# A change to a kernel

A Trainium2 kernel in raw Bass. Each change is traced through the code before it is run; then its result is given, and at the end why.

## The inputs

The reference program's inputs, by name, type and shape:

~~~text
L0_attn_x: float32 [1, 2048, 128]
L0_attn_Wq: float32 [128, 1024]
L0_attn_bq: float32 [1024]
L0_attn_Wk: float32 [128, 1024]
L0_attn_bk: float32 [1024]
L0_attn_Wv: float32 [128, 1024]
L0_attn_bv: float32 [1024]
L0_attn_Wo: float32 [1024, 128]
L0_attn_bo: float32 [128]
L0_ffn_ln1_w: float32 [128]
L0_ffn_ln2_w: float32 [128]
L0_ffn_Wq: float32 [128, 128]
L0_ffn_bq: float32 [128]
L0_ffn_Wk: float32 [128, 32]
L0_ffn_bk: float32 [32]
L0_ffn_Wv: float32 [128, 32]
L0_ffn_bv: float32 [32]
L0_ffn_qn_w: float32 [8]
L0_ffn_kn_w: float32 [8]
L0_ffn_Wg: float32 [8, 8]
L0_ffn_bg: float32 [8]
L0_ffn_Wo: float32 [128, 128]
L0_ffn_bo: float32 [128]
L0_ffn_Wr: float32 [128, 8]
L0_ffn_br: float32 [8]
L0_ffn_W1: float32 [8, 128, 512]
L0_ffn_b1: float32 [8, 512]
L0_ffn_W2: float32 [8, 256, 128]
L0_ffn_b2: float32 [8, 128]
L1_attn_norm_w: float32 [128]
L1_attn_in_proj_w: float32 [772, 128]
L1_attn_conv_w: float32 [256, 4]
L1_attn_conv_b: float32 [256]
L1_attn_A_log: float32 [4]
L1_attn_D: float32 [4]
L1_attn_dt_bias: float32 [4]
L1_attn_out_proj_w: float32 [128, 256]
L1_ffn_w1_w: float32 [512, 128]
L1_ffn_w1_s: float32 [512]
L1_ffn_w2_w: float32 [512, 128]
L1_ffn_w2_s: float32 [512]
L1_ffn_h1_w: float32 [512, 512]
L1_ffn_h1_s: float32 [512]
L1_ffn_h2_w: float32 [512, 512]
L1_ffn_h2_s: float32 [512]
L1_ffn_w3_w: float32 [128, 512]
L1_ffn_w3_s: float32 [128]
~~~

## The kernel

This version passes the check below. Parts that the changes do not touch are left out, as marked.

~~~python
from contextlib import ExitStack
import numpy as np
import concourse.bass as bass
import concourse.mybir as mybir
F32 = mybir.dt.float32
F32R = mybir.dt.float32r
I32, U32 = mybir.dt.int32, mybir.dt.uint32
BF16 = mybir.dt.bfloat16
ALU = mybir.AluOpType
ACT = mybir.ActivationFunctionType
X_AXIS = mybir.AxisListType.X
P = 128
T = 2048
D = 128
NT = T // P
TB = 512
NB = T // TB
TPB = TB // P
# ... lines 19 to 25 left out
E, HID = 8, 256
# ... lines 27 to 34 left out
SLOTS = NT + E - 1
GROUP = 4
NG = -(-SLOTS // GROUP)
# ... lines 38 to 41 left out
        self.eng, self.sem, self.n = eng, sem, 0
# ... lines 43 to 60 left out
def build(nc, io, out):
    ctx = ExitStack()
    with ctx:
        def sb(name, cols, dt=F32, rows=P):
            return ctx.enter_context(nc.sbuf_tensor(name, [rows, cols], dt))
        def sem(name):
            return ctx.enter_context(nc.semaphore(name))
        res = sb("res", NT * D)[:, :].rearrange("p (i d) -> p i d", i=NT)
        sizes = (("xn", NT * D), ("xnT", T), ("row", 1024), ("r1", 14400), ("r2", 20480), ("r3", 10080))
        smalls = [("consts", 2 * P + 2 * NT * 4, F32), ("small", 512, F32),
                  ("stats", NT * 6, F32)]
        consts, small, stats = (sb(*a) for a in smalls)
# ... lines 73 to 78 left out
        ident = consts[:, 0:P]
        tri = consts[:, P:2 * P]
        cosT = consts[:, 2 * P:2 * P + 4 * NT].rearrange("p (i f) -> p i f", i=NT)
        sinT = consts[:, 2 * P + 4 * NT:2 * P + 8 * NT].rearrange("p (i f) -> p i f", i=NT)
# ... lines 83 to 182 left out
        ysb = r3[:, 0:SLOTS * D].rearrange("p (t d) -> p t d", t=SLOTS)
# ... lines 184 to 194 left out
        hs_ = r2[:, 10240:10240 + SLOTS * D].rearrange("p (t d) -> p t d", t=SLOTS)
        xsh, xsl = r1r[:, 8192:8192 + SLOTS * D], r1r[:, 11136:11136 + SLOTS * D]
# ... lines 197 to 247 left out
        cum_parts = consts[:, 2 * P:3 * P]
# ... lines 249 to 262 left out
        ps = ctx.enter_context(nc.psum_tensor("ps", [P, 8, 512], F32))
        vw_rows = nc.dram_tensor("summary_value_rows", (HEADS * NC, D), F32, kind="Internal").ap()
        hbuf = nc.dram_tensor("rows_by_expert", (SLOTS * P, D), F32, kind="Internal").ap()
        b1_rows = nc.dram_tensor("bias_rows", (E, 2 * HID), F32, kind="Internal").ap()
        ybuf = nc.dram_tensor("expert_rows", (SLOTS * P, D), F32, kind="Internal").ap()
# ... lines 268 to 281 left out
        s_qkvc = sem("qkv_copied")
        s_ssq = sem("square_sums")
        s_qksd = sem("qk_root")
        s_pad = sem("zeros_written")
        s_xnTc = sem("xnT_copied")
        s_sel = sem("row_selector_ready")
        s_sq = sem("squared")
        s_split = sem("block_splits_ready")
        s_ksplit = sem("key_splits_ready")
        s_kt = sem("first_keys_transposed")
        s_kc = sem("transposed_keys_copied")
        s_sqt = sem("first_query_stacks_filled")
        s_sqc = sem("first_query_stacks_copied")
        s_skt = sem("first_key_stacks_spread")
        s_skc = sem("first_key_stacks_copied_by_act")
        s_krep = sem("key_rows_spread_by_dma")
        s_vp = sem("values_ready")
        s_summ = sem("chunk_means_ready")
        s_kbd = sem("summary_kv_placed")
        s_vwr = sem("summary_values_in_dram")
        s_vws = sem("summary_values_compact")
        s_msk = sem("diagonals_masked")
        s_og = sem("gated")
        s_wsm = sem("gate_and_router_weights_scaled")
        s_h2 = sem("h2_ready")
        s_rden = sem("sums_inverted")
        s_mf = sem("shared_bank_filled")
        s_mr = sem("shared_bank_read")
        s_sub = sem("summary_shifted")
        s_ex = sem("summary_exponentials")
        s_pr = sem("summary_probabilities")
        s_qk = sem("score_pairs")
        s_exp = sem("exponentials")
        s_pv = sem("value_products")
        s_accc = sem("attention_block_copied")
        s_sd2 = sem("x_mid_root")
        s_moew = sem("expert_weights_loaded")
        s_biasw = sem("expert_biases_loaded")
        s_blank = sem("blank_tile")
        s_blanked = sem("slot_rows_blanked")
        s_whi = sem("expert_weights_high")
        s_wsp = sem("expert_weights_split")
        s_bsp = sem("expert_biases_split")
        s_cnt = sem("expert_counts_in_partition")
        s_cnts = sem("expert_counts_summed")
        s_slot = sem("slots_ready")
        s_exp_t = sem("tile_experts_ready")
        s_scat = sem("rows_scattered")
        s_hs = [sem(f"slot_rows_loaded{g}") for g in range(NG // 2)]
        s_xsT = sem("slot_rows_transposed")
        s_xsh = sem("slot_rows_high")
        s_xsl = sem("slot_rows_split")
        s_up = sem("expert_up_products")
        s_sg = sem("expert_sigmoids")
        s_moea = sem("expert_activations")
        s_amT = sem("expert_activations_transposed")
        s_amh = sem("expert_activations_high")
        s_aml = sem("expert_activations_split")
        s_dn = sem("expert_down_products")
        s_yev = sem("expert_rows_copied")
        s_yb = sem("expert_rows_stored")
        s_yg = [sem(f"token_rows_gathered{q}") for q in range(NB)]
        s_l1w = sem("layer1_weights_loaded")
        s_xn2 = sem("xn1_ready")
        s_xs = sem("xs_ready")
        s_inp = sem("in_proj_scaled")
        s_pj = sem("ssm_projected")
        s_pja = sem("ssm_projections_read_by_act")
        s_pjv = sem("ssm_projections_read_by_dve")
        s_xth = sem("convolution_tanh")
        s_diag = sem("taps_as_diagonals_and_rows_scaled")
        s_taprow = sem("taps_on_all_partitions")
        s_tap = sem("tap_weights_ready")
        s_inh = sem("in_proj_and_taps_high")
        s_xsTh = sem("xs_T_high")
        s_xnTh = sem("xn1_T_high")
        s_cvr = sem("convolutions_read")
        s_z2 = sem("z_gates_ready")
        s_dta = sem("dt_for_act")
        s_dtb = sem("dt_from_act")
        s_av = sem("decay_rates_ready")
        s_cumr = sem("cumulative_decay_rows_ready")
        s_cstep = sem("chunk_dve_steps")
        s_c1 = sem("chunk_products")
        s_cd = sem("chunk_decay_difference")
        s_ce = sem("chunk_exponentials")
        s_cm = sem("chunk_operands_from_pool")
        s_cx = sem("chunk_operands_from_dve")
        s_cy = sem("chunk_outputs")
        s_cg = sem("chunk_gated")
        s_ch = sem("chunk_state_ready")
        s_co = sem("chunk_projected")
        s_ca = sem("chunk_added")
# ... lines 375 to 413 left out
        FIRST = {(a, qb): of_round(2 * a, qb)[0] for a, qb in PAIRED}
        LAST = {(a, qb): of_round(2 * a + 1, qb)[-1] for a, qb in PAIRED}
        KEYS_AT = [next(k for k in of_round(0, qb) if BLOCKS[k][3] or BLOCKS[k][2] == TPB * qb) for qb in range(NB)]
        END = [of_round(NKV - 1, qb)[-1] for qb in range(NB)]
        DIAG = [k for k, (g, qb, kt, _) in enumerate(BLOCKS) if kt >= TPB * qb]
        SHARED = 7
        CHAIN = (("OT", 1, 0), ("GATE", 1, 2), ("WO", 2, 3), ("XT", 1, 2), ("LOGITS", 1, 2))
        CHAIN_FROM = (64, 88, 118, 0)
        ASKED = sorted(
            [(at + 2 * n, 2, "QKV", (b, n), None, 0) for b, at in ((2, 15), (3, 20)) for n in range(2)]
            + [(at, 1, "KEYS", b, None, 0) for b, at in ((1, 5), (2, 34.5), (3, 62))]
            + [(3 * g - 3, 2, "QUERIES", (0, g), None, 0) for g in range(1, NKV)]
            + [(at, 2, "QUERIES", (b, g), ("KEYS", b), 1) for b, steps in
               ((1, (13, 17, 22, 25)), (2, (34.6, 44, 58, 66)), (3, (82, 92, 107, 123))) for g, at in enumerate(steps)]
            + [(36, 4, "KV", 0, ("KEYS", 2), 0), (35, 6, "GMAT", 0, ("KV", 0), 1), (41, 6, "G0", 0, ("KV", 0), 1),
               (48, 4, "VW", 0, ("KV", 0), 1)]
            + [(LAST[r] + LAG + 1, 2, "ATT", r, None, 0) for r in PAIRED]
            + [(54 + 6 * u, 1, "SCORE", u, ("TRANSPOSE", u - 2) if u > 1 else ("VW", 0), 1) for u in range(NT)]
            + [(54 + 6 * u, 1, "TRANSPOSE", u, ("SCORE", u), 4) for u in range(NT)]
            + [(54 + 6 * u, 1, "OUTPUT", u, ("TRANSPOSE", u), 1) for u in range(NT)]
            + [(at, parts, what, b, (CHAIN[n - 1][0], b) if n else ("ATT", (1, b)), gap)
               for b, at in enumerate(CHAIN_FROM) for n, (what, parts, gap) in enumerate(CHAIN)],
            key=lambda e: e[0])
        REST = {"GATE": 2}
        AUX, ended, at = [], {}, 0
        while len(AUX) < len(ASKED):
            ready = [e for e in ASKED if e[2:4] not in ended and e[0] <= at
                     and (e[4] is None or e[4] in ended and ended[e[4]] + e[5] <= at)]
            if ready:
                _, parts, what, which, _, _ = ready[0]
                AUX.append((range(at, at + parts), what, which))
                ended[what, which] = at + parts - 1
                at += parts + REST.get(what, 0)
            else:
                at += 1
        NAUX = len(AUX)
        AUX_AT = {}
        for n, (steps, what, which) in enumerate(AUX):
            for part, at in enumerate(steps):
                AUX_AT.setdefault(at, []).append((n, what, which, part, len(steps)))
        aux_index = {(what, which): n for n, (_, what, which) in enumerate(AUX)}
# ... lines 455 to 460 stand in the diff
                  (w1f[:, 2048:4096], w1h[:, 2048:4096], w1l[:, 2048:4096])]
        def early(b):
            return [(what, b) for what in ("D0", "D1", "C", "B")]
        def late(b):
            return [(what, b) for what in ("z0", "z1", "c0", "c1")]
        PROJ = ([("XS", 0)] + early(0) + late(0)[:2] + [("XS", 1)] + late(0)[2:3] + early(1) + [("XS", 2)] + late(0)[3:]
                + early(2) + [("XS", 3)] + late(1)[:2] + early(3) + late(1)[2:] + [("T", 0)] + late(2) + [("T", 1)]
                + late(3) + [("T", 2), ("T", 3), ("A", 0)])
        EARLY = [u for u in PROJ if u[0] not in ("z0", "z1", "c0", "c1")]
        READ_BY_ACT = [u for u in EARLY if u[0] in ("D0", "D1", "C", "B")]
        READ_BY_DVE = [u for u in EARLY if u not in READ_BY_ACT]
        def proj_bank(what, b):
            return EARLY.index((what, b)) % 4 if (what, b) in EARLY else 4 + ("z0", "z1", "c0", "c1").index(what)
        def proj_done(what, b):
            return PROJ.index((what, b)) + 1
        def act_read(what, b):
            return READ_BY_ACT.index((what, b)) + 1
        def dve_read(what, b):
            return READ_BY_DVE.index((what, b)) + 1
        def summ_chunks(m):
            return (m + 1) * NC // NB
        def summ_tile(u):
            return u // TPB, u % TPB
        SLOT = lambda b, o: 2 * FO * b + o
        NCH = NT
        FFN_PE = [("UP", 0, o) for o in range(FO)]
        for b in range(NB):
            FFN_PE += [("MID1", b, o) for o in range(FO)]
            for o in range(FO):
                FFN_PE += [("MID2", b, o)] + ([("UP", b + 1, o)] if b < NB - 1 else [])
            FFN_PE += [("DOWN", b, 0)]
        FFN_BANKS, holder, turn = {}, {}, 0
        for unit in FFN_PE:
            FFN_BANKS[unit] = []
            for part in range(2 if unit[0] == "UP" else 1):
                bank = 4 + turn % 4
                FFN_BANKS[unit].append((bank, holder.get(bank)))
                holder[bank] = unit + (part,)
                turn += 1
        def ffn_bank(what, b, o, part=0):
            return FFN_BANKS[what, b, o][part][0]
        def group_tiles(g):
            return range(GROUP * g, min(GROUP * g + GROUP, SLOTS))
# ... lines 504 to 510 left out
        def _(sp):
# ... lines 512 to 516 left out
            sp.dma_start(consts[:, :], io["consts"]).then_inc(s_const, 16)
# ... lines 518 to 549 left out
            sp.dma_start(hbuf.rearrange("(t p) d -> p t d", p=P), along(blank, SLOTS)).then_inc(s_blanked, 16)
# ... lines 551 to 554 left out
            sp.wait_ge(s_mr, aux_index["VW", 0] + 1)
# ... lines 556 to 572 left out
            sp.wait_ge(s_mr, aux_index["QUERIES", (NB - 1, NKV - 1)] + 1)
            sp.dma_start(w1, io["f_W1"].rearrange("e p f -> p e f")).then_inc(s_moew, 16)
            sp.wait_ge(s_mr, aux_index["SCORE", NT - 1] + 1)
# ... lines 576 to 590 left out
            sp.wait_ge(s_scat, 16 * NT)
            for g in range(0, NG, 2):
# ... lines 593 to 595 left out
            for g in range(NG):
                n = len(group_tiles(g))
                sp.wait_ge(s_yev, GROUP * g + n)
                sp.dma_start(ybuf[P * GROUP * g:P * (GROUP * g + n), :].rearrange("(t p) d -> p t d", p=P),
                             ysb[:, GROUP * g:GROUP * g + n, :]).then_inc(s_yb, 16)
            for b in range(NB):
                sp.wait_ge(s_fin, b + 1)
                sp.dma_start(out[TB * b:TB * b + TB, :].rearrange("(i p) d -> p i d", p=P),
                             res[:, TPB * b:TPB * b + TPB, :]).then_inc(s_out, 16)
            sp.wait_ge(s_out, 16 * NB)
        @block.gpsimd
        def _(pool):
            step = Steps(pool, s_g)
            pool.memset(blank, 0.0).then_inc(s_blank, 1)
            pool.wait_ge(s_blank, 1)
            pool.memset(wg, 0.0).then_inc(s_pad, 1)
            pool.wait_ge(s_pad, 1)
            step.alone(pool.memset(vp[:, :, :, :], 0.0))
            for g in range(NKV):
                at = (QD + 1) * (g % 2) + QD
                step.mark(pool.memset(vp[:, :, g, at:at + 1], 1.0))
                step.settle()
            pool.sem_inc(s_vp, 1)
            pool.wait_ge(s_const, 16)
            at = slice(0, 32)
            step.alone(pool.tensor_copy(selk[at].rearrange("p (j y) -> p j y", j=REP), along(ident[at, at], REP)))
            pool.sem_inc(s_sel, 1)
            step.alone(pool.memset(kbd[:, :, :, :], 0.0))
            pool.memset(vbd[:, :, :, :], 0.0).then_inc(s_pad, 1)
            pool.wait_ge(s_pad, 2)
            for k in DIAG:
                if k == DIAG[NKV * TPB]:
                    pool.wait_ge(s_wrest, 16 * 23)
                    step.alone(pool.tensor_scalar(wo, wo, 0.5, None, ALU.mult))
                    step.alone(pool.tensor_scalar(bgc, bgc, 0.5, None, ALU.mult))
                    pool.tensor_scalar(wr, wr, ln2, None, ALU.mult).then_inc(s_wsm, 1)
                    pool.wait_ge(s_wsm, 1)
                off = BLOCKS[k][3]
                for n in (2 * k, 2 * k + 1):
                    pool.wait_ge(s_exp, n + 1)
                    blk = probs[:, n % PBUFS, :, off:off + P]
                    pool.tensor_tensor(blk, blk, along(tri, 2), ALU.mult).then_inc(s_msk, 1)
            pool.wait_ge(s_blanked, 16 * 2)
            pool.wait_ge(s_h2, 1)
            pool.wait_ge(s_slot, 1)
            for i in range(NT):
                pool.indirect_dma_start(hbuf, bass.IndirectOffsetOnAxis(ap=slot_u[:, i:i + 1], axis=0),
                                        h2[:, i, :], None).then_inc(s_scat, 16)
            pool.wait_ge(s_yb, 16 * NG)
            for i in range(NT):
                pool.indirect_dma_start(tg[:, i, :], None, ybuf,
                                        bass.IndirectOffsetOnAxis(ap=slot_u[:, i:i + 1], axis=0)
                                        ).then_inc(s_yg[i // TPB], 16)
            pool.memset(hst, 0.0).then_inc(s_ch, 1)
            for b in range(NB):
                pool.wait_ge(s_xn2, TPB * (b + 1))
                blk = slice(TPB * b, TPB * b + TPB)
                pool.tensor_tensor(res[:, blk, :], res[:, blk, :], xn[:, blk, :], ALU.add).then_inc(s_xnd, 1)
            pool.wait_ge(s_xnd, NB)
            pool.wait_ge(s_z2, 2 * NB)
            pool.wait_ge(s_pja, len(READ_BY_ACT))
            pool.wait_ge(s_av, 1)
            for i in range(NCH):
                b = i % 2
                if i >= 2:
                    pool.wait_ge(s_cy, i - 1)
                pool.wait_ge(s_ce, 2 * i + 1)
                pool.wait_ge(s_cx, 2 * i + 1)
                pool.tensor_tensor(mm[:, b], ed[:, b], along(gm[:, b, :], NH), ALU.mult).then_inc(s_cm, 1)
                pool.wait_ge(s_ce, 2 * i + 2)
                pool.tensor_tensor(cs[:, b], ec[:, b], along(CT[:, P * i:P * i + P], NH), ALU.mult
                                   ).then_inc(s_cm, 1)
        @block.scalar
        def _(act):
            step = Steps(act, s_a)
            def block_roots(b):
                at = slice(TPB * b, TPB * b + TPB)
                act.wait_ge(s_var, 2 * b + 1)
                act.activation(sd[:, at], mv[:, at, 1], ACT.Sqrt, bias=LN_EPS).then_inc(s_sd, 1)
                act.wait_ge(s_var, 2 * b + 2)
                act.activation(sd2[:, at], ms[:, at], ACT.Sqrt, bias=RMS_EPS).then_inc(s_sd, 1)
            def features_copied(b):
                act.wait_ge(s_xnT, b + 1)
                act.activation(xnT[:, b * TB:b * TB + TB], ps[:, b, :], ACT.Copy).then_inc(s_xnTc, 1)
            def squared(b):
                act.wait_ge(s_qkvc, TPB * (b + 1))
                act.activation(sq_first, qkv[:, b, :, 0:160], ACT.Square).then_inc(s_sq, 1)
            block_roots(0)
            block_roots(1)
            features_copied(0)
            block_roots(2)
            features_copied(1)
            squared(0)
            features_copied(2)
            act.wait_ge(s_ssq, 1)
            squared(1)
            block_roots(3)
# ... lines 693 to 702 left out
            for k in range(LAST_STEP + 1):
# ... lines 704 to 721 left out
                if k in TANH_AT:
                    act.wait_ge(s_wsm, 1)
                    act.wait_ge(s_mf, aux_index["GATE", TANH_AT[k]] + 1)
                    act.activation(gate, ps[:, SHARED, :], ACT.Tanh, bias=bgc, scale=0.5).then_inc(s_mr, 1)
            def weights_high(n):
                w, hi, _ = WSPLIT[n]
# ... lines 728 to 748 left out
            for step_ in range(SLOTS + 2):
                if step_ % GROUP == 0 and step_ // GROUP + 1 < NG:
                    slots_high(step_ // GROUP + 1)
                if step_ < SLOTS:
# ... lines 753 to 757 left out
                if 1 <= step_ <= SLOTS:
# ... lines 759 to 763 left out
                if step_ >= 2:
                    t = step_ - 2
                    act.wait_ge(s_dn, t + 1)
                    act.activation(ysb[:, t, :], ps[:, 6 + t % 2, 0:D], ACT.Copy).then_inc(s_yev, 1)
            act.activation(warm[:, 1:2], warm[:, 0:1], ACT.Sqrt)
            for whole, hi, _ in FSPLIT:
# ... lines 770 to 864 left out
            def decays(i):
                b = i % 2
                act.wait_ge(s_cd, NH * (i + 1))
                act.activation(ed[:, b], ed[:, b], ACT.Exp).then_inc(s_ce, 1)
                act.wait_ge(s_c1, i + 1)
                if i >= 2:
                    act.wait_ge(s_cm, 2 * (i - 1))
                    act.wait_ge(s_ch, i)
                act.activation(ec[:, b], ps[:, 1, :].rearrange("p (h t) -> p h t", h=NH), ACT.Exp).then_inc(s_ce, 1)
            for o in range(FO):
                up_tanh(0, o)
                if o >= 1:
                    gated_high(0, o - 1)
            for b in range(NB):
                for o in range(FO):
                    if o == 0:
                        gated_high(b, FO - 1)
                    if o % 2 == 0:
                        decays(SLOT(b, o) // 2)
                    middle_gelu(b, o)
                for o in range(FO):
                    if o and b < NB - 1:
                        gated_high(b + 1, o - 1)
                    if o % 2 == 0:
                        decays(SLOT(b, FO + o) // 2)
                    last_gelu(b, o)
                    if b < NB - 1:
                        up_tanh(b + 1, o)
        @block.tensor
        def _(pe):
            pe.wait_ge(s_const, 16)
            def normed_transposed(b):
                for i in range(TPB * b, TPB * b + TPB):
                    pe.wait_ge(s_xn, i + 1)
                    m = pe.transpose(ps[:, b, (i % TPB) * P:(i % TPB) * P + P], xn[:, i, :], ident)
                m.then_inc(s_xnT, 1)
            def qkv_products(bank, b, i):
                t = (TPB * b + i) * P
                at = (i % 2) * QKV_W
                return pe.matmul(ps[:, bank, at:at + QKV_W], xnT[:, t:t + P], wqkv, start=True, stop=True)
            def qkv_of(b):
                pe.wait_ge(s_wsc, 1)
# ... lines 907 to 918 stand in the diff
                                     ident)
                return m
            def queries_transposed(bank, g, tiles=range(TPB)):
                for i in tiles:
                    src = qhl_f[:, i, REP * g:REP * g + REP].rearrange("p j r s d -> p (j r s d)")
                    m = pe.transpose(ps[:, bank, P * i:P * i + P], src, ident)
                return m
            pe.wait_ge(s_ksplit, 1)
            pe.wait_ge(s_qkvc, TPB)
            keys_transposed(4).then_inc(s_kt, 1)
# ... lines 929 to 934 stand in the diff
            pe.matmul(ps[:, 1, :], selk[0:32, :], keysT[0:32, :], start=True, stop=True).then_inc(s_skt, 1)
            for k in range(LAST_STEP + 1):
# ... lines 937 to 942 stand in the diff
                    elif k == 1:
                        pe.wait_ge(s_qkvc, 2 * TPB)
                    elif k == of_round(1, 0)[0]:
                        pe.wait_ge(s_krep, key_rows(0))
                    elif qb and k == KEYS_AT[qb]:
                        pe.wait_ge(s_krep, key_rows(qb))
                        pe.wait_ge(s_vp, 2 + qb)
                    if k and k == of_round(g, qb)[0]:
                        pe.wait_ge(s_mr, aux_index["QUERIES", (qb, g)] + 1)
                    for n in (2 * k, 2 * k + 1):
                        if n >= SBUFS:
                            pe.wait_ge(s_exp, n - SBUFS + 1)
                        elif n == 1:
                            pe.wait_ge(s_xnTc, NB)
                        for h in range(2):
                            j = 2 * (n % 2) + h
                            m = pe.matmul(ps[:, 2 * (n % SBUFS) + h, off:TB],
                                          kst[32 * j:32 * j + 32, g, P * kt:P * kt + P],
                                          qst[32 * j:32 * j + 32, g, qb * TB + off:qb * TB + TB],
                                          start=True, stop=True)
                        m.then_inc(s_qk, 1)
                if LAG <= k < STEPS + LAG:
                    v = k - LAG
                    g, qb, kt, off = BLOCKS[v]
                    r = (g // 2, qb)
                    n = PAIRED.index(r)
                    if v == FIRST[r]:
                        if n:
                            pe.wait_ge(s_accc, n)
                    if kt >= TPB * qb:
                        pe.wait_ge(s_msk, 2 * (DIAG.index(v) + 1))
                    else:
                        pe.wait_ge(s_exp, 2 * v + 2)
                    for j in range(REP):
                        m = pe.matmul(ps[32 * j:32 * j + 32, 6, off:TB], vp[:, kt, g, :],
# ... lines 978 to 983 stand in the diff
                    elif not part:
                        pe.wait_ge(s_qkvc, 2 * TPB)
                    def share(count):
                        return range(count * part // parts, count * (part + 1) // parts)
                    if what == "QKV":
                        b, half = which
                        for i in share(2):
                            a = qkv_products(SHARED, b, 2 * half + i)
                    elif what == "KEYS":
                        pe.wait_ge(s_ksplit, which + 1)
                        a = keys_transposed(SHARED)
                    elif what == "QUERIES":
                        pe.wait_ge(s_split, which[0] + 1)
                        a = queries_transposed(SHARED, which[1], share(TPB))
                    elif what == "KV":
                        pe.wait_ge(s_w0, 16 * 9)
                        pe.wait_ge(s_summ, 1)
                        for j in share(2 * HC):
                            w = wk0 if j < HC else wv0
                            a = pe.matmul(ps[:, SHARED, NC * j:NC * j + NC], w[:, P * (j % HC):P * (j % HC) + P], summT,
                                          start=True, stop=True)
                    elif what in ("GMAT", "G0"):
                        pe.wait_ge(s_kbd, 1)
                        for j in share(HC):
                            w = wqT[:, j, :] if what == "GMAT" else bq0[:, j:j + 1].broadcast_to([P, P])
                            a = pe.matmul(ps[:, SHARED, 64 * j:64 * j + 64], w,
                                          kbd[:, j].rearrange("p a c -> p (a c)"), start=True, stop=True)
                    elif what == "VW":
                        pe.wait_ge(s_kbd, 2)
                        for j in share(HC):
                            a = pe.matmul(ps[64 * (j % 2):64 * (j % 2) + 64, SHARED, P * (j // 2):P * (j // 2) + P],
                                          vbd[:, j].rearrange("p a c -> p (a c)"), wo0[:, j, :], start=True, stop=True)
                    elif what == "SCORE":
                        m, i = summ_tile(which)
                        w = summ_chunks(m)
                        t = P * (TPB * m + i)
                        a = pe.matmul(ps[:, SHARED, 0:HEADS * w].rearrange("p (h c) -> p h c", h=HEADS),
                                      xnT[:, t:t + P], gmat[:, :, 0:w], start=True, stop=True)
                    elif what == "TRANSPOSE":
                        pe.wait_ge(s_pr, which + 1)
                        for q in range(summ_tile(which)[0] + 1):
                            a = pe.transpose(ps[:, SHARED, P * q:P * q + P], pr[:, which % 2, P * q:P * q + P], ident)
                    elif what == "OUTPUT":
                        m = summ_tile(which)[0]
                        if m < NB - 1:
                            pe.wait_ge(s_vws, 16 * 10)
                        for q in range(m + 1):
                            a = pe.matmul(ps[:, SHARED, 0:D], ptr[:, P * q:P * q + P], vws[m][:, q, :],
                                          start=(q == 0), stop=(q == m))
                    elif what == "ATT":
                        n = PAIRED.index(which)
                        pe.wait_ge(s_accc, n + 1)
                        for i in share(TPB):
                            a = pe.transpose(ps[:, SHARED, P * i:P * i + P], accT[:, n % 2, P * i:P * i + P], ident)
                    elif what == "OT":
                        for i in range(TPB):
                            a = pe.transpose(ps[:, SHARED, P * i:P * i + P], att[:, TPB * which + i, :], ident)
                    elif what == "GATE":
                        pe.wait_ge(s_wrest, 16 * 23)
                        a = pe.matmul(ps[:, SHARED, :], wg, oT, start=True, stop=True)
                    elif what == "WO":
                        pe.wait_ge(s_og, which + 1)
                        pe.wait_ge(s_wsm, 1)
                        for i in share(TPB):
                            a = pe.matmul(ps[:, SHARED, P * i:P * i + P], oT[:, P * i:P * i + P], wo,
                                          start=True, stop=True)
                    elif what == "XT":
                        for i in range(TPB):
                            a = pe.transpose(ps[:, SHARED, P * i:P * i + P], xn[:, TPB * which + i, :], ident)
                    else:
                        for i in range(TPB):
                            a = pe.matmul(ps[:, SHARED, E * i:E * i + E], oT[:, P * i:P * i + P], wr,
                                          start=True, stop=True)
# ... lines 1057 to 1062 stand in the diff
                      ).then_inc(s_cnts, 1)
            pe.wait_ge(s_diag, 1)
            for m in range(MI):
                pe.matmul(ps[:, 6 + m, :], tri[:, P - 1:P].broadcast_to([P, P]),
                          cdiag[:, m].rearrange("p k j -> p (k j)"), start=True, stop=True).then_inc(s_taprow, 1)
            def slots_transposed(g):
                pe.wait_ge(s_hs[g // 2], 16)
                if g >= 2:
                    pe.wait_ge(s_xsl, g - 1)
                for n, t in enumerate(group_tiles(g)):
# ... lines 1073 to 1078 stand in the diff
            pe.wait_ge(s_bsp, 1)
            for step_ in range(SLOTS + 2):
                if step_ % GROUP == 0 and step_ // GROUP + 1 < NG:
                    slots_transposed(step_ // GROUP + 1)
                if step_ < SLOTS:
                    t = step_
                    e = pe.value_load(expert_i[0:1, t:t + 1], min_val=0, max_val=E - 1)
                    cols_ = bass.ds(e * (2 * HID), 2 * HID)
                    dst = ps[:, 2 + t % 2, :]
                    x = slice(P * t, P * t + P)
                    pe.wait_ge(s_xsl, t // GROUP + 1)
                    if t >= 2:
                        pe.wait_ge(s_moea, t - 1)
                    pe.matmul(dst, pick[0:STACK, t:t + 1].broadcast_to([STACK, P]), biases[:, 0:2 * HID],
                              start=True, stop=False)
                    pe.matmul(dst, xsh[:, x], w1h[:, cols_], start=False, stop=False)
                    pe.matmul(dst, xsh[:, x], w1l[:, cols_], start=False, stop=False)
                    pe.matmul(dst, xsl[:, x], w1h[:, cols_], start=False, stop=True).then_inc(s_up, 1)
                if 1 <= step_ <= SLOTS:
                    t = step_ - 1
                    pe.wait_ge(s_moea, t + 1)
                    if t >= 2:
                        pe.wait_ge(s_aml, t - 1)
                    for c in range(FC):
                        m = pe.transpose(ps[:, 4 + t % 2, P * c:P * c + P], am[:, t % 2, P * c:P * c + P], ident)
                    m.then_inc(s_amT, 1)
                if step_ >= 2:
                    t = step_ - 2
                    e = pe.value_load(expert_i[0:1, t:t + 1], min_val=0, max_val=E - 1)
                    dst = ps[:, 6 + t % 2, 0:D]
                    pe.wait_ge(s_aml, t + 1)
                    if t >= 2:
                        pe.wait_ge(s_yev, t - 1)
                    pe.matmul(dst, pick[0:STACK, t:t + 1].broadcast_to([STACK, P]), biases[:, 2 * HID:],
                              start=True, stop=False)
                    for c in range(FC):
                        cols_ = bass.ds(e * (FC * D) + c * D, D)
                        x = slice(P * c, P * c + P)
                        pe.matmul(dst, ath[:, t % 2, x], w2h[:, cols_], start=False, stop=False)
# ... lines 1118 to 1123 stand in the diff
            for what, b in PROJ:
                bank = proj_bank(what, b)
                if (what, b) in EARLY:
                    n = EARLY.index((what, b))
                    if n >= 4 and EARLY[n - 4] in READ_BY_ACT:
                        pe.wait_ge(s_pja, act_read(*EARLY[n - 4]))
                    elif n >= 4:
                        pe.wait_ge(s_pjv, dve_read(*EARLY[n - 4]))
                elif b >= 1:
                    if what[0] == "z":
                        pe.wait_ge(s_z2, 2 * (b - 1) + int(what[1]) + 1)
                    else:
                        pe.wait_ge(s_cvr, 2 * (b - 1) + int(what[1]) + 1)
                x = (xsTh[:, PAD + b * TB:PAD + b * TB + TB], xsTl[:, PAD + b * TB:PAD + b * TB + TB])
                if what == "XS":
                    for i in range(TPB):
                        pe.wait_ge(s_xs, TPB * b + i + 1)
                        m = pe.transpose(ps[:, bank, P * i:P * i + P], xs[:, TPB * (b % 2) + i, :], ident)
                    m.then_inc(s_pj, 1)
                elif what in ("D0", "D1"):
                    pe.wait_ge(s_pjv, dve_read("XS", b))
                    for n in range(2):
                        t = PAD + (TPB * b + 2 * int(what[1]) + n) * P
                        m = product(pe, ps[:, bank, 132 * n:132 * n + 132], (xsTh[:, t:t + P], xsTl[:, t:t + P]),
                                    (wBdh, wBdl), start=True, stop=True)
                    m.then_inc(s_pj, 1)
                elif what == "C":
                    product(pe, ps[:, bank, :], (wCh, wCl), x, start=True, stop=True).then_inc(s_pj, 1)
                elif what == "B":
                    product(pe, ps[:, bank, :], (wBh, wBl), x, start=True, stop=True).then_inc(s_pj, 1)
                elif what in ("z0", "z1"):
                    cols_ = slice(P * int(what[1]), P * int(what[1]) + P)
                    product(pe, ps[:, bank, :], (wzh[:, cols_], wzl[:, cols_]), x, start=True, stop=True
                            ).then_inc(s_pj, 1)
                elif what in ("c0", "c1"):
                    m_ = int(what[1])
                    for k in range(KW):
                        at = slice(b * TB + k, b * TB + k + TB)
                        m = product(pe, ps[:, bank, :], (ctaph[:, m_, k, :], ctapl[:, m_, k, :]),
                                    (xsTh[:, at], xsTl[:, at]), start=(k == 0), stop=(k == KW - 1))
                    m.then_inc(s_pj, 1)
                elif what == "T":
                    for i in range(TPB):
                        pe.wait_ge(s_xn2, TPB * b + i + 1)
                        m = pe.transpose(ps[:, bank, P * i:P * i + P], xn[:, TPB * b + i, :], ident)
                    m.then_inc(s_pj, 1)
                else:
                    pe.wait_ge(s_av, 1)
                    pe.matmul(ps[:, bank, 0:NT * NH], tri, av.rearrange("p i h -> p (i h)"), start=True, stop=True)
                    pe.matmul(ps[:, bank, P:2 * P], av2.rearrange("p r i h -> p (r i h)"), tri, start=True, stop=True
# ... lines 1174 to 1180 left out
            def bank_free(unit):
                for bank, before in FFN_BANKS[unit]:
# ... lines 1183 to 1281 left out
        def _(dve):
# ... lines 1283 to 1332 left out
            def values_placed(b):
# ... lines 1334 to 1339 left out
                dve.sem_inc(s_vp, 1)
# ... lines 1341 to 1352 left out
            def keys_split(b):
# ... lines 1354 to 1363 left out
                dve.sem_inc(s_ksplit, 1)
            def split(b):
# ... lines 1366 to 1370 left out
                dve.sem_inc(s_split, 1)
            def block_taken(b):
                for i in range(TPB):
                    dve.wait_ge(s_qkvp, TPB * b + i - i % 2 + 2)
                    qkv_taken(b, i, ps[:, 4 + 2 * b + i // 2, (i % 2) * QKV_W:(i % 2) * QKV_W + QKV_W]
                              ).then_inc(s_qkvc, 1)
# ... lines 1377 to 1380 left out
            dve.wait_ge(s_qkvc, TPB)
# ... lines 1382 to 1394 left out
            dve.wait_ge(s_qkvc, 2 * TPB)
# ... lines 1396 to 1432 left out
            events = sorted([(steps[-1], 3, n) for n, (steps, _, _) in enumerate(AUX)]
# ... lines 1434 to 1441 left out
            for _, kind, n in events:
                if kind == 1:
                    dve.wait_ge(s_pv, LAST[PAIRED[n]] + 1)
                    if n >= 2:
                        dve.wait_ge(s_mr, aux_index["ATT", PAIRED[n - 2]] + 1)
# ... lines 1447 to 1457 left out
                if kind == 4:
                    dve.wait_ge(s_qkvc, TPB * (n + 1))
# ... lines 1460 to 1469 left out
                if kind == 5:
                    dve.wait_ge(s_mr, aux_index["QUERIES", (n - 1, NKV - 1)] + 1)
                    split(n)
                    continue
                if kind == 4.8:
# ... lines 1475 to 1477 left out
                    else:
                        dve.wait_ge(s_mr, aux_index["KEYS", n - 1] + 1)
# ... lines 1480 to 1494 left out
                if kind == 7:
                    dve.wait_ge(s_mr, aux_index["GATE", n] + 1)
                    dve.scalar_tensor_tensor(oT, gate, 1.0, oT, ALU.add, ALU.mult).then_inc(s_og, 1)
                    continue
                _, what, which = AUX[n]
                if what == "GATE":
                    continue
                dve.wait_ge(s_mf, n + 1)
                bank = ps[:, SHARED, :]
                if what == "SCORE":
                    m, i = summ_tile(which)
                    u, w = which, summ_chunks(m)
                    blk = sc[:, u % 2, :, 0:w]
                    ended = sc[:, u % 2, :, w - NC // NB:w]
                    dve.tensor_tensor(blk, bank[:, 0:HEADS * w].rearrange("p (h c) -> p h c", h=HEADS),
# ... lines 1510 to 1514 left out
                elif what == "TRANSPOSE":
                    w = HEADS * summ_chunks(summ_tile(which)[0])
                    dve.tensor_copy(ptr[:, 0:w], bank[:, 0:w]).then_inc(s_mr, 1)
                elif what == "OUTPUT":
                    tile = res[:, which, :]
                    dve.tensor_tensor(tile, tile, bank[:, 0:D], ALU.add).then_inc(s_mr, 1)
                elif what == "QKV":
                    b, half = which
                    for i in range(2):
                        m = qkv_taken(b, 2 * half + i, bank[:, i * QKV_W:(i + 1) * QKV_W])
                        m.then_inc(s_qkvc, 1)
                    dve.wait_ge(s_qkvc, TPB * b + 2 * half + 2)
                    dve.sem_inc(s_mr, 1)
                elif what == "KEYS":
                    dve.wait_ge(s_krep, key_rows(which - 1))
                    step.alone(dve.tensor_copy(keysT, bank))
                    dve.sem_inc(s_kc, 1)
                    dve.sem_inc(s_mr, 1)
                elif what == "QUERIES":
                    b, g = which
                    dve.tensor_copy(qst[:, g, b * TB:b * TB + TB], bank).then_inc(s_mr, 1)
                elif what == "KV":
                    dve.wait_ge(s_pad, 2)
                    for src, bias_, bd, scale in ((0, bk0, kbd, HD ** -0.5), (256, bv0, vbd, 1.0)):
                        step.alone(dve.tensor_tensor(kvb, bank[:, src:src + 256].rearrange("p (j c) -> p j c", j=HC),
# ... lines 1540 to 1544 left out
                        dve.sem_inc(s_kbd, 1)
                    dve.sem_inc(s_mr, 1)
                elif what in ("GMAT", "G0", "VW"):
                    dst = {"GMAT": gmat, "G0": g0, "VW": vw}[what]
                    dve.tensor_copy(dst.rearrange("p a b -> p (a b)"), bank).then_inc(s_mr, 1)
                elif what == "ATT":
                    a, qb = which
                    r = PAIRED.index(which)
                    src = bank.rearrange("p (ij m) -> p ij m", m=32)
# ... lines 1554 to 1565 left out
                    dve.sem_inc(s_mr, 1)
                elif what == "WO":
                    blk = xn[:, TPB * which:TPB * which + TPB, :]
                    dve.tensor_tensor(blk, blk, bank.rearrange("p (i d) -> p i d", d=D), ALU.add).then_inc(s_mr, 1)
                    dve.wait_ge(s_mr, n + 1)
                    tiles_ = range(TPB * which, TPB * which + TPB)
# ... lines 1572 to 1577 left out
                    at = slice(TPB * which, TPB * which + TPB)
                    step.alone(dve.tensor_tensor(ms2[:, at], mv2[:, at, 0], mv2[:, at, 0], ALU.mult))
                    step.alone(dve.tensor_tensor(ms2[:, at], ms2[:, at], mv2[:, at, 1], ALU.add))
                    if which == NB - 1:
                        dve.sem_inc(s_var, 1)
                elif what in ("OT", "XT"):
                    dve.tensor_copy(oT, bank).then_inc(s_mr, 1)
                else:
                    dve.tensor_copy(lgraw[:, TPB * which:TPB * which + TPB, :].rearrange("p i e -> p (i e)"),
                                    bank[:, 0:TPB * E]).then_inc(s_mr, 1)
# ... lines 1588 to 1603 left out
            dve.sem_inc(s_h2, 1)
# ... lines 1605 to 1645 left out
            dve.sem_inc(s_diag, 1)
# ... lines 1647 to 1662 left out
            dve.sem_inc(s_inp, 1)
# ... lines 1664 to 1674 left out
            for step_ in range(SLOTS + 1):
                if step_ % GROUP == 0 and step_ // GROUP + 1 < NG:
                    slots_low(step_ // GROUP + 1)
                if step_ < SLOTS:
# ... lines 1679 to 1696 left out
            def normalised(q):
                dve.wait_ge(s_yg[q], 16 * TPB)
# ... lines 1699 to 1775 left out
            bank = ps[:, proj_bank("A", 0)]
            step.mark(dve.tensor_copy(cum_hi, bank[:, P:2 * P]))
            step.mark(dve.tensor_copy(cums, bank[:, 0:NT * NH].rearrange("p (i h) -> p i h", i=NT)))
            step.settle()
            step.mark(dve.tensor_copy(cum_parts[0:64], cum_hi_f[0:64]))
            dve.tensor_tensor(cum_parts[64:P], bank[64:P, P:2 * P], cum_hi_f[64:P], ALU.subtract
# ... lines 1782 to 1846 left out
            def finished(b):
                dve.wait_ge(s_ca, TPB * (b + 1))
                dve.sem_inc(s_fin, 1)
# ... lines 1850 to 1881 left out
def kernel(**inputs):
# ... lines 1883 to 1925 left out
    arrays["consts"] = np.concatenate([np.eye(P, dtype=np.float32), np.triu(np.ones((P, P), np.float32)),
# ... lines 1927 to 1937 left out
~~~

## The check

Each version is built for the chip and then run in the instruction-level simulator with its race detector on. The run must end, and the outputs must be finite and agree with the reference within bounds. A version can fail by a data race, a semaphore race, a deadlock, NaN or inf, wrong values, a read of memory that it has not written, or a refusal by the build. The simulator fills memory that was never written with NaN and refuses most reads of bytes that still belong to an earlier tile.

## Change 1, to the kernel above

~~~diff
--- before.py
+++ after.py
@@ -455,6 +455,9 @@
         aux_end = lambda what, which: AUX[aux_index[what, which]][0][-1]
         LAST_STEP = AUX[-1][0][-1]
         SUMM_EXP = {aux_end("SCORE", u) + 2: u for u in range(NT)}
+        LAST_CHAIN = {AUX[aux_index[what, which]][0][0]: n for what, which, n in
+                      (("ATT", (1, NB - 1), 3), ("OT", NB - 1, 3), ("GATE", NB - 1, 2), ("WO", NB - 1, 5),
+                       ("XT", NB - 1, 2), ("LOGITS", NB - 1, 4))}
         TANH_AT = {aux_end('GATE', b): b for b in range(NB)}
         ROOT_AT = 32
         WSPLIT = [(w1f[:, 0:2048], w1h[:, 0:2048], w1l[:, 0:2048]), (w2f, w2h, w2l),
@@ -907,12 +910,18 @@
                 pe.wait_ge(s_xnTc, b + 1)
                 for i in range(TPB):
                     qkv_products(4 + 2 * b + i // 2, b, i).then_inc(s_qkvp, 1)
+            busy_w, busy_x = consts[:, 0:64].bitcast(BF16), consts[:, 0:2 * P].bitcast(BF16)
+            def kept_busy(bank, n):
+                for _ in range(n):
+                    pe.matmul(ps[:, bank, :], busy_w, busy_x, start=True, stop=True)
             normed_transposed(0)
             normed_transposed(1)
             qkv_of(0)
             normed_transposed(2)
             qkv_of(1)
             normed_transposed(3)
+            pe.wait_ge(s_qkvc, TPB)
+            kept_busy(4, 10)
             def keys_transposed(bank):
                 for i in range(TPB):
                     m = pe.transpose(ps[:, bank, P * i:P * i + P], khl_f[:, i].rearrange("p g s r d -> p (g s r d)"),
@@ -929,6 +938,7 @@
             pe.wait_ge(s_xnTc, 1)
             pe.wait_ge(s_split, 1)
             queries_transposed(0, 0).then_inc(s_sqt, 1)
+            kept_busy(4, 2)
             pe.wait_ge(s_kc, 1)
             pe.wait_ge(s_sel, 1)
             pe.wait_ge(s_xnTc, 2)
@@ -937,6 +947,7 @@
                 if k < STEPS:
                     g, qb, kt, off = BLOCKS[k]
                     if k == 0:
+                        kept_busy(4, 3)
                         pe.wait_ge(s_sqc, 1)
                         pe.wait_ge(s_skc, 1)
                         pe.wait_ge(s_vp, 2)
@@ -978,6 +989,8 @@
                                       probs[:, (2 * v + j // 2) % PBUFS, j % 2, off:TB],
                                       start=(v == FIRST[r]), stop=(v == LAST[r]))
                     m.then_inc(s_pv, 1)
+                if k in LAST_CHAIN:
+                    kept_busy(0, LAST_CHAIN[k])
                 for n, what, which, part, parts in AUX_AT.get(k, ()):
                     if n and not part:
                         pe.wait_ge(s_mr, n)
@@ -1057,6 +1070,7 @@
                     if part == parts - 1:
                         a.then_inc(s_mf, 1)
             tot = upto.rearrange("p (e i) -> p e i", e=E)[:, :, NT - 1]
+            kept_busy(0, 8)
             pe.wait_ge(s_cnt, 1)
             pe.matmul(ps[:, 5, 0:E], tri, tot, start=True, stop=True)
             pe.matmul(ps[:, 5, E:2 * E], tri[:, P - 1:P].broadcast_to([P, P]), tot, start=True, stop=True
@@ -1073,6 +1087,11 @@
                     m = pe.transpose(ps[:, g % 2, P * n:P * n + P], hs_[:, t, :], ident)
                 m.then_inc(s_xsT, 1)
             pe.wait_ge(s_exp_t, 1)
+            for i in range(NT // 2, NT):
+                pe.wait_ge(s_scat, 16 * i)
+                kept_busy(0, 4)
+            pe.wait_ge(s_scat, 16 * NT)
+            kept_busy(0, 20)
             slots_transposed(0)
             pe.wait_ge(s_tap, MI)
             pe.wait_ge(s_wsp, 3)
@@ -1118,6 +1137,13 @@
                         pe.matmul(dst, ath[:, t % 2, x], w2l[:, cols_], start=False, stop=False)
                         m = pe.matmul(dst, atl[:, t % 2, x], w2h[:, cols_], start=False, stop=(c == FC - 1))
                     m.then_inc(s_dn, 1)
+            pe.wait_ge(s_yev, SLOTS)
+            for g in range(NG):
+                pe.wait_ge(s_yb, 16 * (g + 1))
+                kept_busy(0, 4 if g >= NG - 2 else 0)
+            for i in range(TPB):
+                pe.wait_ge(s_yg[0], 16 * (i + 1))
+                kept_busy(0, 5)
             pe.wait_ge(s_inp, 1)
             pe.wait_ge(s_tap, MI + 2)
             pe.wait_ge(s_flo, len(FSPLIT) + 2)
~~~

### Trace

1. Hunks in order.
- LAST_CHAIN: a map from a first step number to a count, for the last block's ATT, OT, GATE, WO, XT and LOGITS.
- `busy_w`, `busy_x`: bf16 views of `consts` columns 0:64 and 0:256. `kept_busy(bank, n)` issues n matmuls of 512 columns into one PSUM bank, with no increment.
- `pe.wait_ge(s_qkvc, TPB)`, then ten into bank 4.
- Two into bank 4 after `s_sqt`, ahead of the wait on `s_kc`.
- Three into bank 4 at k == 0.
- LAST_CHAIN counts into bank 0.
- Eight into bank 0 before the `s_cnt` wait.
- Waits on `s_scat` at 16*i for i = 8..15 and at 256, with bank 0 matmuls.
- Wait on `s_yev` at SLOTS, then `s_yb` at 16*(g+1), then `s_yg[0]` at 16*(i+1), with bank 0 matmuls.

2. Are the operands legal and written? `consts[:, 0:64].bitcast(BF16)` is 128 bf16 columns and `consts[:, 0:2 * P].bitcast(BF16)` is 512. The output is 512 fp32, one whole 2 KiB bank. Both inputs are SBUF bf16 and the output is fp32 PSUM. The bytes arrive with `sp.dma_start(consts[:, :], ...)` on `s_const`, and PE begins with `pe.wait_ge(s_const, 16)`. The bytes are fp32 0.0 and 1.0, whose halves are 0x0000 and 0x3F80, so the products are finite. `cum_parts = consts[:, 2 * P:3 * P]` starts just past the view, so its later rewrite does not touch what PE reads.

3. Ten matmuls into bank 4. `block_taken(b)` reads bank 4 + 2*b + i//2, so block 0 reads banks 4 and 5 and block 1 reads 6 and 7. Each of its tiles increments `s_qkvc`; the value 4 means that block 0 has been read. The new wait stands ahead of the writes, and `keys_transposed(4)` then overwrites the bank in PE order. Block 0 needs `s_qkvp`, incremented earlier by PE, so the wait can be met.

4. Two matmuls into bank 4. The order on PE is `keys_transposed(4).then_inc(s_kt, 1)`, waits on `s_xnTc` 1 and `s_split` 1, `queries_transposed(0, 0)`, `kept_busy(4, 2)`, then `pe.wait_ge(s_kc, 1)`. Can the first copy of the transposed keys still be reading bank 4? The copier of the first keys stands in omitted lines (1382 to 1394, or 693 to 702 on ACT). If it precedes `split(0)` on DVE and settles, the wait on `s_split` covers it. If it follows, PE overwrites a bank under read: a collision and wrong keys. The printed lines do not settle the place, so this stays possible.

5. Three matmuls at k == 0. They follow the waits on `s_kc` and `s_xnTc` 2, so the key copy is over. Bank 0 (query stacks) and bank 1 (key stacks) are not touched. The later scores that reach bank 4 come from PE itself.

6. LAST_CHAIN and bank 0. Score pair n goes to banks 2*(n % SBUFS) and 2*(n % SBUFS) + 1, which ACT reads. With `4 * (qb + 1)` key tiles for four key groups there would be 16 + 32 + 48 + 64 = 160 steps, and the printed start steps (QUERIES for block 3 at 82 to 123) fit blocks in qb order. The last ATT is asked for at `LAST[r] + LAG + 1`, hence 160 + LAG. The value product of block 159 was issued at k = 159 + LAG, behind the mask wait on all DIAG entries. Each mask waits on `s_exp` n + 1, and the value product of block 159 itself waits on `s_exp` at 2 * 159 + 2 = 320. ACT runs in order, so all exponentials have left banks 0 to 5. OT, GATE, WO, XT and LOGITS depend on ATT (1, 3) and start later. The eight after the loop are covered likewise.

7. Bank 0 in the scatter phase. The next use is `slots_transposed(0)`, on PE, after these matmuls. Counts use bank 5 and taps banks 6 and 7. No printed reader of bank 0 is live. Can the waits be met? Pool scatters after `s_blanked`, `s_h2` and `s_slot`, none of which needs a PE instruction behind this point by the printed lines, and `s_hs` already depended on all scatters. No cycle.

8. What may meet `pe.wait_ge(s_scat, 16 * i)`? Pool runs `for i in range(NT)` with `indirect_dma_start(...).then_inc(s_scat, 16)` and no wait between, so up to 16 DMAs share the semaphore in flight. First trip: i = 8 waits for 128. Eight finished DMAs give 128; so do seven finished ones (112) plus sixteen single increments spread over the other nine. Middle, i = 12: 192 out of 256 behaves likewise. Last, i = 15: 240 may be fifteen whole DMAs or sixteen with one increment missing from each. The Trainium skill's DMA page, "Why a DMA increments its semaphore by 16", says that engines finish independently and that increments of several DMAs in flight on one semaphore can fill each other's count. The only earlier wait on it, on SP, is `sp.wait_ge(s_scat, 16 * NT)`, the full total, which has one meaning. The new waits below 256 do not.

9. Is that harmless since PE reads no scattered row? For values yes: bank 0 is scratch and only the time of the matmuls changes. The check however names a semaphore race apart from a data race, as a wait that different increments can meet. These waits fit it whether or not data hangs on them.

10. `s_yb`. SP issues six stores, NG = ceil(23 / 4) = 6, each after `s_yev` but never after the previous store's completion. `pe.wait_ge(s_yb, 16)` at g = 0 can be reached by shares of stores 0 and 1. PE waits `s_yev` 23 first, which lets all six be in flight. g = 5 waits 96, the total, and is sound; g = 0..4 are not. Pool's wait was only `16 * NG`.

11. `s_yg[0]`. Four gathers go out without a wait between, and PE waits 16, 32, 48, 64. Only 64 is the total, which is what `normalised(q)` waits for with `16 * TPB`. The first three repeat step 8. Bank 0 itself is safe here: the last group using it is g = 4, and PE waited for `s_xsl` through 6 before tile 20. The waits cannot deadlock, since stores and gathers need nothing from PE after the last `s_dn`.

12. Weighing. The three partial-wait families are certain from printed lines on every schedule: shared DMA semaphores, several in flight, intermediate thresholds. The bank 4 overwrite ahead of `s_kc` would be met earlier in time but rests on unseen order. Values, space, operands and progress raise no fault. The forecast is a semaphore race, first at `pe.wait_ge(s_scat, 16 * i)` with i = 8.

Verdict before the run: it fails with a semaphore race (chance of passing: 20 in 100).

### Result

The version failed with a data race.

~~~text
PsumBankConflict: PSUM bank conflict (core 0): PE WRITE(ps) and the earlier Activation READ(ps) both use PSUM bank 4, partitions 0-31, and nothing orders them: the earlier instruction is Activation instruction #18 and engine PE is only synchronized with Activation instructions through #15.
Prior Instruction I-765 : ACT Activation wait:S[first_keys_transposed]>=1 out=[dt.float32r@r2r_set+19712:[[20480, 128], [1, 512]]] in=[dt.float32@ps_set+2048:[[4096, 128], [1, 512]], 0, 1, 0] func=ActivationFunctionType.Copy  update:S[transposed_keys_copied]++1
Current Instruction I-2477 :  PE Matmult out=[dt.float32@ps_set+2048:[[4096, 128], [1, 512]]] in=[dt.bfloat16@consts_set:[[768, 128], [1, 512]], dt.bfloat16@consts_set:[[768, 128], [1, 128]]] start_tensor_calc=True stop_tensor_calc=True tile_size=(128, 128) tile_position=(0, 0) 
~~~

## Trying a fix

Step 4 found it: `kept_busy(4, 2)` precedes `pe.wait_ge(s_kc, 1)`, while I-765 on Activation reads bank 4 and then raises `transposed_keys_copied`; PE write I-2477 is ordered only through #15, not #18. Bank 5 needs no new wait: `pe.wait_ge(s_qkvc, TPB)` already covers its readers.

~~~diff
--- before.py
+++ after.py
@@ -939,5 +939,5 @@
             pe.wait_ge(s_split, 1)
             queries_transposed(0, 0).then_inc(s_sqt, 1)
-            kept_busy(4, 2)
+            kept_busy(5, 2)
             pe.wait_ge(s_kc, 1)
             pe.wait_ge(s_sel, 1)
~~~

Bank 5 was last read by `block_taken(0)`, which the wait for `s_qkvc` at TPB covers, and its next writes come from PE. The three matmuls at k == 0 follow `s_kc`, so bank 4 is free there. The main risk is the fault of steps 8, 10 and 11: the partial waits on `s_scat`, `s_yb` and `s_yg[0]` remain, and a semaphore race hidden by the first stop may now show. Chance of passing: 36 in 100.

The patched version failed with a semaphore race.

~~~text
SemaphoreRace: PE (I-4851) waits for semaphore $164 rows_scattered >= 128, which can be met by Pool (I-525) (incremented it to 16), Pool (I-528) (incremented it to 32), Pool (I-531) (incremented it to 48), Pool (I-534) (incremented it to 64), Pool (I-537) (incremented it to 80), Pool (I-540) (incremented it to 96), Pool (I-543) (incremented it to 112), Pool (I-546) (incremented it to 128) and also by Pool (I-549) (incremented it to 144), Pool (I-552) (incremented it to 160), Pool (I-555) (incremented it to 176), Pool (I-558) (incremented it to 192), Pool (I-561) (incremented it to 208), Pool (I-564) (incremented it to 224), Pool (I-567) (incremented it to 240), Pool (I-570) (incremented it to 256): on hardware the wait may pass after either.
~~~

### A second try, on top of the first

The first fault is gone: the run now stops at a semaphore race it hid, as steps 8 and 12 foresaw. PE's I-4851 waits for `rows_scattered` at 128, the change's `pe.wait_ge(s_scat, 16 * i)` with i = 8. Pool's scatters I-525 to I-546 add 8 x 16 = 128, but I-549 to I-570, up to 256, are issued with no wait between. Their increments are ordered neither after PE's wait nor after the counted ones. Steps 10 and 11 name the same slip: `s_yb` at 16 to 80 of 96, and `s_yg[0]` at 16 to 48 of 64. A repair must wait only for totals. Keeping all matmuls, some ahead of and some after each total, needs no new semaphore and does not serialise the DMAs.

~~~diff
--- before.py
+++ after.py
@@ -1089,5 +1089,4 @@
             pe.wait_ge(s_exp_t, 1)
             for i in range(NT // 2, NT):
-                pe.wait_ge(s_scat, 16 * i)
                 kept_busy(0, 4)
             pe.wait_ge(s_scat, 16 * NT)
@@ -1139,10 +1138,9 @@
                     m.then_inc(s_dn, 1)
             pe.wait_ge(s_yev, SLOTS)
-            for g in range(NG):
-                pe.wait_ge(s_yb, 16 * (g + 1))
-                kept_busy(0, 4 if g >= NG - 2 else 0)
-            for i in range(TPB):
-                pe.wait_ge(s_yg[0], 16 * (i + 1))
-                kept_busy(0, 5)
+            kept_busy(0, 4)
+            pe.wait_ge(s_yb, 16 * NG)
+            kept_busy(0, 4 + 5 * (TPB - 1))
+            pe.wait_ge(s_yg[0], 16 * TPB)
+            kept_busy(0, 5)
             pe.wait_ge(s_inp, 1)
             pe.wait_ge(s_tap, MI + 2)
~~~

Each remaining wait on `s_scat`, `s_yb` and `s_yg[0]` asks for the full 256, 96 or 64, so every increment is counted. The matmul counts stay at 32 + 20, 8 and 20, all into bank 0. Moving them earlier crosses no printed reader: bank 0's last slot group is behind `s_xsl`, and `s_yev` is still awaited. No wait depends on later PE work. A reader of bank 0 in left-out lines is the remaining risk, and it looks small. Chance of passing: 88 in 100.

The patched version passed the check.

The second run shows bank 4 cured and the third passes; neither was run on a chip. Both faults are cured. The matmuls stay, but their pacing on single scatters, stores and gathers is given up. Try 2's "must wait only for totals" is too strong: for the scatters, a semaphore for each DMA, in the manner of `s_hs`, would also do. No message named `s_yb` or `s_yg[0]`, so those edits are not proven alone. Try 1 also took for granted that no left-out line still reads bank 5 where the two matmuls now stand; the printed code does not show this, and it rests on the runs, which reported no conflict there.

## Why change 1 failed

What protected bank 4 before the change was an absence: no PE write to it stood between `s_kt` and `pe.wait_ge(s_kc, 1)`. The deciding rule comes from the message and the Trainium skill's PSUM page: two engines on one bank and quadrant need an order. On a chip (not run) an overlap raises `PSUM_COLLISION` and gives the reader wrong data; even without overlap, an early overwrite would corrupt the keys.

The second fault has its own rule. A wait for a count of DMA increments is sound against an increment it did not count only if that increment is ordered after the wait or after the increments that were counted. DMAs issued back to back on one semaphore give neither order. Before the change the printed waits on `s_scat`, `s_yb` and `s_yg` asked for full totals, which left no uncounted increment.

The trace in hindsight. Step 4 found the place and the right question, then left it at "this stays possible"; step 12 ranked it below the partial waits. The printed code gave more weight than that: the wait that releases bank 4 is `pe.wait_ge(s_kc, 1)`, it stands after the new matmuls, and the two waits ahead name `xnT` copies and query splits. Step 4 left open that `s_split` covers a copy on DVE; by the message the copy runs on Activation.

Steps 8 and 12 were right about `s_scat`: once bank 4 was mended, the run stopped at the very wait that they name, with i = 8. Step 12 erred in taking it for the first fault to be reported. Steps 10 and 11 apply the same count to `s_yb` and `s_yg[0]`, but no run reached those partial waits, and the patched version lacks them. The scratch matmuls read no moved row, as step 9 says, so their values do not depend on these waits; the check reports the race all the same.

To carry over. When filler matmuls are added on PE, find for their PSUM bank the last reader on another engine and the PE wait that its increment meets; the filler must stand after that wait, or use a bank whose readers are already awaited. When a filler is paced by a DMA semaphore, check that no later DMA in flight can meet the count.
